# A change to a kernel

A Trainium2 kernel in raw Bass. Each change is traced through the code before it is run; then its result is given, and at the end why.

## The inputs

From the reference program:

~~~python
kernel_name = 'mk_xattn_ffn_d1_seqx_r8_17efa5'
~~~

The reference program's inputs, by name, type and shape:

~~~text
x: float32 [32, 64, 512]
ctx_4096: float32 [32, 64, 512]
L0_xattn_Wq: float32 [64, 64]
L0_xattn_bq: float32 [64]
L0_xattn_Wk: float32 [64, 64]
L0_xattn_bk: float32 [64]
L0_xattn_Wv: float32 [64, 64]
L0_xattn_bv: float32 [64]
L0_xattn_Wo: float32 [64, 64]
L0_xattn_bo: float32 [64]
L0_ffn_qweight: int32 [64, 512]
L0_ffn_qzeros: int32 [4, 64]
L0_ffn_scales: float16 [4, 512]
L0_ffn_g_idx: int32 [512]
L0_ffn_bias: float16 [512]
~~~

## The kernel

This version passes the check below. Parts that the changes do not touch are left out, as marked.

~~~python
from contextlib import ExitStack
import concourse.bass as bass
from concourse import mybir
F32 = mybir.dt.float32
BF16 = mybir.dt.bfloat16
F16 = mybir.dt.float16
I32 = mybir.dt.int32
ALU = mybir.AluOpType
ACT = mybir.ActivationFunctionType
AX = mybir.AxisListType
P = 128
B, C, T = 32, 64, 512
H, WIN = 8, 16
HD = C // H
HH = H // 2
PAIRS = 2
NB = 2 * PAIRS
STEPS = B // NB
QB = 16
KB = 32
NU = T // QB
LEFT = WIN // 2
TP = (NU - 1) * QB + KB
OCT = 8
NQ = NU // 4
SLOTS = 8
GROUPS, IN_F, OUT_F = 4, 512, 512
NIB = 8
KC = IN_F // P
EPS = 1e-5
MASKED = -1e30
SUM_LAG, NORM_LAG = 1, 2
TURN_LAG, REST_LAG, VALUE_LAG = 4, 5, 6
S_BANKS = 3
LEVELS = 5
LAST_ON_BANK = {0: 6, 1: 7, 2: 5}
class Step:
    def __init__(self, i, k):
        self.i, self.k = i, k
        self.par = k % 2
    def after(self, per, event=0):
        return self.i * (2 * per) + (self.k * per + event + 1)
    def before(self, per):
        return self.i * (2 * per) + self.k * per
    def shift(self, d):
        return Step(self.i, self.k + d)
def run_steps(eng, step):
    step(Step(0, 0), False, False, True, True)
    step(Step(0, 1), False, True, True, True)
    with eng.Fori(0, (STEPS - 4) // 2) as i:
        step(Step(i, 2), True, True, True, True)
        step(Step(i, 3), True, True, True, True)
    step(Step(0, STEPS - 2), True, True, True, True)
    step(Step(0, STEPS - 1), True, True, True, False)
    step(Step(0, STEPS), True, True, False, False)
    step(Step(0, STEPS + 1), True, False, False, False)
def lagged(s, lag, cur, done, at):
    if s >= lag:
        return [(at, s - lag)] if cur else []
    return [(at.shift(-1), s - lag + SLOTS)] if done else []
def build(nc, x, ctx_in, wq, bq, wk, bk, wv, bv, wo, bo, qweight, qzeros, scales, g_idx, bias, out):
# ... lines 62 to 64 left out
    with ExitStack() as es:
        def sb(name, shape, dt=F32):
            return es.enter_context(nc.sbuf_tensor(name, shape, dt))
        def ps(name):
            return es.enter_context(nc.psum_tensor(name, [P, 512], F32))
        def sem(name):
            return es.enter_context(nc.semaphore(name))
        x_sb = sb("x_sb", [P, PAIRS, T])
        c_sb = sb("c_sb", [P, PAIRS, T])
# ... lines 74 to 76 left out
        xn = sb("xn", [P, PAIRS, T])
        q32 = sb("q32", [P, T])
        k32 = sb("k32", [P, T])
        q_parts = sb("q_parts", [P, 2, PAIRS, T], F16)
        k_parts = [sb(f"k_parts{i}", [P, 2, PAIRS, TP], F16) for i in range(2)]
        q_diag = [sb(f"q_diag{i}", [P, 2 * PAIRS * NU, H, QB], F16) for i in range(2)]
        v32 = sb("v32", [P, 2, TP])
        vt32 = sb("vt32", [P, 2 * NU * KB])
        v_parts = sb("v_parts", [P, 2, 2 * NU * KB], F16)
        v_diag = sb("v_diag", [P, 2 * 2, NU, HH, NB, HD], F16)
        row_max = sb("row_max", [P, S_BANKS, 16], BF16)
        probs = sb("probs", [P, NU // OCT, OCT, NB, KB])
# ... lines 89 to 91 left out
        pt = sb("pt", [P, 2, 2, 4, P], F16)
        att = sb("att", [P, NQ, 2, 64])
        xr_sb = sb("xr_sb", [P, PAIRS, T])
        x1 = sb("x1", [P, PAIRS, T])
        stats2 = sb("stats2", [P, PAIRS, 6])
        mean_var2 = sb("mean_var2", [P, PAIRS, 2])
        rstd2 = sb("rstd2", [P, PAIRS])
# ... lines 99 to 104 stand in the diff
        ff16 = sb("ff16", [P, PAIRS, T], F16)
        ffb = sb("ffb", [P, T], F16)
        wq_t = sb("wq_t", [P, P])
        wk_t = sb("wk_t", [P, P])
        wv_t = sb("wv_t", [P, P])
        wo_t = sb("wo_t", [P, 4, P])
        bq_sb = sb("bq_sb", [P, 1])
        bk_sb = sb("bk_sb", [P, 1])
        bv_sb = sb("bv_sb", [P, 2])
        bo_sb = sb("bo_sb", [P, 1])
        bias_sb = sb("bias_sb", [P, OUT_F], F16)
        ident = sb("ident", [P, P])
        ident16 = sb("ident16", [P, P], F16)
        minus_ident = sb("minus_ident", [P, P], BF16)
        row_pick = sb("row_pick", [P, P], BF16)
        window = sb("window", [P, 16, KB], BF16)
# ... lines 121 to 164 stand in the diff
        xr_in = sem("xr_in")
        stored = [sem(f"stored{i}") for i in range(PAIRS)]
        half_ready = sem("half_ready")
        x_stats = sem("x_stats")
        x_var = sem("x_var")
        x_rstd = sem("x_rstd")
        x1_stats = sem("x1_stats")
# ... lines 172 to 200 left out
        x1_ready = sem("x1_ready")
        x2_ready = sem("x2_ready")
        x2_main = sem("x2_main")
        x2_rest = sem("x2_rest")
        ft_done = sem("ft_done")
        ft_out = sem("ft_out")
        ff_done = sem("ff_done")
# ... lines 208 to 214 stand in the diff
            return view[bass.ds(at.i * 2 + at.k, 1), :, :, :].rearrange("n p q t -> (n p) q t")
        def bank_of_probs(k):
            return probs[:, k // 2, :, k % 2:NB:2, :]
        def half_of_blocks(tile, part):
            n = NU // 2 * KB
            return tile.rearrange("p (f c) -> p f c", f=2)[:, :, part * n:(part + 1) * n]
        def of_head(q, h):
            rows = slice(h * NB * HD, (h + 1) * NB * HD)
            return (att[rows, q, :, :].rearrange("p f (u t) -> p (f u) t", t=QB),
                    ps_o[rows, :].rearrange("p (a h t) -> p a h t", h=HH, t=QB)[:, :, h, :])
# ... lines 225 to 238 stand in the diff
            def store(at):
# ... lines 240 to 277 stand in the diff
                    load(Step(i, k))
                    load_residual(Step(i, k - 2))
                    store(Step(i, k - 3))
            load(Step(0, STEPS - 1))
            load_residual(Step(0, STEPS - 3))
            store(Step(0, STEPS - 4))
            load_residual(Step(0, STEPS - 2))
            store(Step(0, STEPS - 3))
            load_residual(Step(0, STEPS - 1))
            store(Step(0, STEPS - 2))
            store(Step(0, STEPS - 1))
            for pr in range(PAIRS):
# ... lines 290 to 301 stand in the diff
            def root(at, mv, var_done, rs, rs_done):
                pool.wait_ge(var_done, at.after(2, 1))
                pool.tensor_tensor(rs[:, :], mv[:, :, 1], eps[:, :], ALU.add).then_inc(rs_done, 1)
                pool.wait_ge(rs_done, at.after(2, 0))
                pool.tensor_tensor(rs[:, :], rs[:, :], minus_half[:, :], ALU.pow).then_inc(rs_done, 1)
            def rest_of_q(at, pr):
                pool.wait_ge(q_out, at.after(2, pr))
                if pr == 0:
                    pool.wait_ge(q_diag_ready, at.before(2))
                pool.tensor_tensor(q_parts[:, 1, pr, :], q32[:, :], q_parts[:, 0, pr, :],
                                   ALU.subtract).then_inc(q_rest, 1)
            def rest_of_k(at, pr):
                pool.wait_ge(k_out, at.after(2, pr))
                real = slice(LEFT, LEFT + T)
                pool.tensor_tensor(k_parts[at.par][:, 1, pr, real], k32[:, :],
                                   k_parts[at.par][:, 0, pr, real], ALU.subtract).then_inc(k_rest, 1)
            def rest_of_v(at, part):
                pool.wait_ge(v_main, at.after(2, part))
                pool.tensor_tensor(half_of_blocks(v_parts[:, 1, :], part), half_of_blocks(vt32[:, :], part),
                                   half_of_blocks(v_parts[:, 0, :], part), ALU.subtract).then_inc(v_rest, 1)
            def sum_rows(at, k):
                pool.wait_ge(exped, at.after(8, k))
                src, width, lo = bank_of_probs(k), KB // 2, 0
                for level in range(LEVELS):
# ... lines 326 to 328 left out
                    if level == LEVELS - 1:
                        if at.k > 0 or k >= 2:
                            pool.wait_ge(inverted, at.before(8) + k - 1)
                        dst = row_sum[:, k % 2, :].unsqueeze(2)
# ... lines 333 to 337 left out
                    pool.tensor_tensor(dst, a, b, ALU.add).then_inc(summing, 1)
                    lo += width
                    width //= 2
            def normalise(at, k):
# ... lines 342 to 344 left out
                pool.tensor_tensor(src, src, inv.unsqueeze(3).broadcast_to([P, OCT, PAIRS, KB]),
                                   ALU.mult).then_inc(normed, 1)
            def step(at, done2, done, cur, nxt):
                for s in range(SLOTS):
                    if nxt and s == 1:
                        root(at.shift(1), mean_var, x_var, rstd, x_rstd)
                    for st, k in lagged(s, SUM_LAG, cur, done, at):
                        sum_rows(st, k)
                    for st, k in lagged(s, NORM_LAG, cur, done, at):
                        normalise(st, k)
                    if done and s == 7:
                        root(at.shift(-1), mean_var2, x1_var, rstd2, x1_rstd)
                    if cur and s in (0, 6):
# ... lines 358 to 360 left out
                    if nxt and s in (4, 5):
                        rest_of_k(at.shift(1), s - 4)
            root(Step(0, 0), mean_var, x_var, rstd, x_rstd)
            for pr in range(PAIRS):
                rest_of_q(Step(0, 0), pr)
                rest_of_k(Step(0, 0), pr)
# ... lines 367 to 373 stand in the diff
                    act.wait_ge(q_rest, at.before(2) + pr)
                if at.k > 0 and pr == 0:
                    act.wait_ge(q_diag_ready, at.before(2))
                act.activation(q32[:, :], ps_m[0][:, :], ACT.Identity, bias=bq_sb[:, 0:1])
                act.activation(q_parts[:, 0, pr, :], ps_m[0][:, :], ACT.Identity,
                               bias=bq_sb[:, 0:1]).then_inc(q_out, 1)
            def k_taken_out(at, pr):
# ... lines 381 to 383 left out
                act.activation(k32[:, :], ps_m[1][:, :], ACT.Identity, bias=bk_sb[:, 0:1])
                act.activation(k_parts[at.par][:, 0, pr, LEFT:LEFT + T], ps_m[1][:, :], ACT.Identity,
                               bias=bk_sb[:, 0:1]).then_inc(k_out, 1)
            def v_half_out(at, half):
                act.wait_ge(v_done, at.after(2, half))
                act.wait_ge(vt_ready, at.before(2))
                act.activation(v32[:, half, LEFT:LEFT + T], ps_m[half][:, :], ACT.Identity,
                               bias=bv_sb[:, half:half + 1]).then_inc(v_out, 1)
            def main_of_v(at, part):
# ... lines 393 to 396 left out
                act.activation(half_of_blocks(v_parts[:, 0, :], part), half_of_blocks(vt32[:, :], part),
                               ACT.Copy).then_inc(v_main, 1)
            def exp_bank(at, k):
# ... lines 400 to 402 left out
                act.activation(bank_of_probs(k),
                               ps_s[k % S_BANKS][:, :].rearrange("p (u q w) -> p u q w", q=PAIRS, w=KB),
                               ACT.Exp, scale=float(HD) ** -0.5).then_inc(exped, 1)
            def main_of_probs(at, q):
# ... lines 407 to 409 left out
                act.activation(pt[:, q % 2, 0, :, :],
                               ps_t[q % 2][:, :].rearrange("p (u c) -> p u c", c=P), ACT.Copy).then_inc(p_main, 1)
            def take_out(at, q):
# ... lines 413 to 415 left out
                for h in range(HH):
                    op = act.activation(*of_head(q, h), ACT.Copy)
                op.then_inc(att_ready, 1)
            def main_of_x2(at, pr):
# ... lines 420 to 422 left out
                act.activation(x2_parts[:, pr, 0, :], x2[:, pr, :], ACT.Copy).then_inc(x2_main, 1)
            def x2_turned_out(at, pr):
# ... lines 425 to 427 left out
                act.activation(x2t[:, pr, :], ps_m[pr][:, :].bitcast(F16), ACT.Copy).then_inc(ft_out, 1)
            def ffn_out(at, pr):
# ... lines 430 to 432 left out
                act.activation(ff16[:, pr, :], ps_m[pr][:, :], ACT.Copy).then_inc(ff_out, 1)
            def step(at, done2, done, cur, nxt):
                for s in range(SLOTS):
# ... lines 436 to 438 left out
                    if cur and s in (0, 2):
# ... lines 440 to 451 left out
                    if cur:
                        exp_bank(at, s)
                    for st, q in lagged(s, TURN_LAG, cur, done, at):
                        main_of_probs(st, q)
                    for st, q in lagged(s, VALUE_LAG, cur, done, at):
                        take_out(st, q)
            for pr in range(PAIRS):
                q_taken_out(Step(0, 0), pr)
# ... lines 460 to 529 stand in the diff
                dve.wait_ge(stats_done, at.after(2, 1))
                dve.memset(gate[:, :], 0.0)
                for pr in range(PAIRS):
                    dve.bn_aggr(mv[:, pr, :], st[:, pr, :]).then_inc(var_done, 1)
            def normed_rows(at, src, dst, mv, rs, ready):
                for pr in range(PAIRS):
                    dve.tensor_scalar(dst[:, pr, :], src[:, pr, :], mv[:, pr, 0:1], rs[:, pr:pr + 1],
                                      ALU.subtract, ALU.mult).then_inc(ready, 1)
# ... lines 538 to 546 left out
            def q_diagonals(at, pr):
# ... lines 548 to 551 left out
                dst = q_diag[at.par][:, :, :, :].rearrange("p (a q u) h t -> p a q u h t", a=2, q=PAIRS)
                for h in range(H):
                    op = dve.tensor_scalar(dst[:, :, pr, :, h, :], src, head_of_row[:, h:h + 1], None, ALU.mult)
                op.then_inc(q_diag_ready, 1)
            def turn_v(at, half):
                dve.wait_ge(v_out, at.after(2, half))
                if half == 0:
                    dve.wait_ge(v_rest, at.before(2))
                keys = v32[:, half, :]
                src = bass.AP(keys.tensor, keys.offset, [keys.ap[0], [QB, NU], [1, KB]])
                dst = vt32[:, half * NU * KB:(half + 1) * NU * KB].rearrange("p (u c) -> p u c", c=KB)
                dve.transpose(dst, src).then_inc(vt_ready, 1)
            def v_diagonals(at, part, batches):
# ... lines 565 to 567 left out
                blocks = slice(part * NU // 2, (part + 1) * NU // 2)
                src = v_parts[:, :, :].rearrange("p a (f u h c) -> p (a f) u h c", f=2, h=HH, c=HD)[:, :, blocks]
                for b in batches:
                    op = dve.tensor_scalar(v_diag[:, :, blocks, :, b, :], src, batch_of_row[:, b:b + 1], None, ALU.mult)
                if batches[-1] == NB - 1:
                    op.then_inc(v_diag_ready, 1)
            def maxima(at, k):
                dve.wait_ge(scored, at.after(8, k))
                dve.tensor_reduce(row_max[:, k % S_BANKS, :],
                                  ps_s[k % S_BANKS][:, :].rearrange("p (c w) -> p c w", w=KB),
# ... lines 578 to 583 left out
            def rest_of_probs(at, q):
                dve.wait_ge(p_main, at.after(8, q))
                dve.tensor_tensor(pt[:, q % 2, 1, :, :], ps_t[q % 2][:, :].rearrange("p (u c) -> p u c", c=P),
                                  pt[:, q % 2, 0, :, :], ALU.subtract).then_inc(p_rest, 1)
            def residual(at, pr):
# ... lines 589 to 592 left out
                dve.scalar_tensor_tensor(x1[:, pr, :], ps_m[pr][:, :], bo_sb[:, 0:1], xr_sb[:, pr, :],
                                         ALU.add, ALU.add).then_inc(x1_ready, 1)
            def moments_x1(at, pr):
                dve.wait_ge(x1_ready, at.after(2, pr))
                statistics(pr, x1, stats2, x1_stats)
                if pr == PAIRS - 1:
                    aggregate(at, stats2, x1_stats, mean_var2, x1_var)
            def norm_x1(at):
                dve.wait_ge(x1_rstd, at.after(2, 1))
                normed_rows(at, x1, x2, mean_var2, rstd2, x2_ready)
            def rest_of_x2(at, pr):
                dve.wait_ge(x2_main, at.after(2, pr))
                dve.wait_ge(x2_ready, at.after(2, pr))
                dve.tensor_tensor(x2_parts[:, pr, 1, :], x2[:, pr, :], x2_parts[:, pr, 0, :],
                                  ALU.subtract).then_inc(x2_rest, 1)
            def outputs(at, pr):
                dve.wait_ge(ff_out, at.after(2, pr))
                dve.wait_ge(out_ready, at.before(2) + pr)
# ... lines 611 to 616 stand in the diff
                        maxima(at, s)
                    for st, q in lagged(s, REST_LAG, cur, done, at):
                        rest_of_probs(st, q)
                    for st, k in lagged(s, SUM_LAG, cur, done, at):
# ... lines 621 to 626 stand in the diff
                    if nxt and s == 1:
                        norm_x(at.shift(1))
                    if done and s in (0, 1):
                        v_diagonals(at.shift(-1), 1, (range(0, 1), range(1, NB))[s])
                    if cur and s in (2, 3):
                        v_diagonals(at, 0, (range(0, 2), range(2, NB))[s - 2])
# ... lines 633 to 635 left out
                        q_diagonals(at.shift(1), s - 4)
                    if done and s in (6, 7):
                        residual(at.shift(-1), s - 6)
                        moments_x1(at.shift(-1), s - 6)
                    if nxt and s in (6, 7):
                        turn_v(at.shift(1), s - 6)
# ... lines 642 to 649 stand in the diff
            turn_v(first, 1)
# ... lines 651 to 673 stand in the diff
                if at.k > 2:
                    pe.wait_ge(ff_out, at.shift(-3).after(2, pr))
            def project_q(at, pr):
                pe.wait_ge(xn_ready, at.after(2, pr))
                if pr == 0:
                    bank_free(at, 0)
                else:
                    pe.wait_ge(q_out, at.after(2, 0))
                pe.matmul(ps_m[0][:, :], wq_t[:, :], xn[:, pr, :], start=True, stop=True).then_inc(q_done, 1)
            def project_k(at, pr):
# ... lines 684 to 688 left out
                pe.matmul(ps_m[1][:, :], wk_t[:, :], c_sb[:, pr, :], start=True, stop=True).then_inc(k_done, 1)
            def project_v(at, half):
                pe.wait_ge(k_out if half else q_out, at.after(2, 1))
                for pr in range(PAIRS):
                    last = pe.matmul(ps_m[half][pr * 64:pr * 64 + 64, :], wv_t[:, half * 64:half * 64 + 64],
                                     c_sb[:, pr, :], start=True, stop=True)
                last.then_inc(v_done, 1)
            def scores(at, k):
                octet, side = k // 2, k % 2
                bank = ps_s[k % S_BANKS]
# ... lines 699 to 705 left out
                rows = slice(side * 64, side * 64 + 64)
                pe.matmul(bank[:, :], row_pick[rows, :],
                          window[rows, :, :].rearrange("p c w -> p (c w)"),
                          start=True, stop=False, skip_group_check=True)
                for u in range(OCT):
                    for pr in range(PAIRS):
                        blk = octet * OCT + u
                        cell = (u * PAIRS + pr) * KB
                        for qp, kp in ((0, 0), (0, 1), (1, 0)):
                            last = pe.matmul(bank[:, cell:cell + KB],
                                             q_diag[at.par][rows, (qp * PAIRS + pr) * NU + blk, :, :]
                                             .rearrange("p h t -> p (h t)"),
                                             k_parts[at.par][rows, kp, pr, blk * QB:blk * QB + KB],
                                             start=False, stop=False, skip_group_check=True)
                last.then_inc(scored, 1)
            def shift_scores(at, k):
                pe.wait_ge(maxed, at.after(8, k))
                pe.matmul(ps_s[k % S_BANKS][:, :].rearrange("p (c w) -> p c w", w=KB), minus_ident[:, :],
                          row_max[:, k % S_BANKS, :].unsqueeze(2).broadcast_to([P, 16, KB]),
                          start=False, stop=True, skip_group_check=True).then_inc(shifted, 1)
            def turn_probs(at, q):
# ... lines 727 to 732 stand in the diff
                                        ident[:, :])
                last.then_inc(turned, 1)
            def values(at, q):
                if q in (0, NQ // 2):
                    pe.wait_ge(v_diag_ready, at.after(2, q // (NQ // 2)))
                pe.wait_ge(p_rest, at.after(8, q))
                if at.k > 0 or q > 0:
                    pe.wait_ge(att_ready, at.before(8) + q)
                for half in range(2):
                    for j in range(4):
                        cell = (half * 4 + j) * 64
                        terms = ((0, 0), (0, 1), (1, 0))
                        for n, (vp, pp) in enumerate(terms):
                            last = pe.matmul(ps_o[:, cell:cell + 64],
                                             v_diag[:, vp * 2 + half, 4 * q + j, :, :, :]
                                             .rearrange("p h b c -> p (h b c)"),
                                             pt[:, q % 2, pp, j, half * 64:half * 64 + 64],
                                             start=n == 0, stop=n == len(terms) - 1)
                last.then_inc(valued, 1)
            def project_out(at, pr, nxt):
# ... lines 753 to 757 left out
                for half in range(2):
                    last = pe.matmul(ps_m[pr][:, :], wo_t[:, 2 * pr + half, :],
                                     att[:, :, half, :], start=half == 0, stop=half == 1)
                last.then_inc(wo_done, 1)
            def turn_x2(at, pr):
                pe.wait_ge(x2_rest, at.after(2, pr))
                for part in range(2):
                    for c in range(KC):
                        n = part * KC + c
                        last = pe.transpose(ps_m[pr][:, :].bitcast(F16)[:, n * P:(n + 1) * P],
                                            x2_parts[:, pr, part, c * P:(c + 1) * P], ident16[:, :])
                last.then_inc(ft_done, 1)
            def feed_forward(at, pr):
                pe.wait_ge(ft_out, at.after(2, pr))
                for n in range(2 * KC):
                    last = pe.matmul(ps_m[pr][:, :], x2t[:, pr, n * P:(n + 1) * P], w_ffn[:, n % KC, :],
                                     start=n == 0, stop=n == 2 * KC - 1)
                last.then_inc(ff_done, 1)
            def step(at, done2, done, cur, nxt):
                for s in range(SLOTS):
                    for st, q in lagged(s, VALUE_LAG, cur, done, at):
                        values(st, q)
                    if cur:
                        shift_scores(at, s)
                    for st, q in lagged(s, TURN_LAG, cur, done, at):
                        turn_probs(st, q)
                    if cur and s < SLOTS - 1:
# ... lines 785 to 790 stand in the diff
                    if done2 and s in (1, 2):
                        feed_forward(at.shift(-2), s - 1)
                    if nxt and s in (2, 3):
                        project_q(at.shift(1), s - 2)
                    if nxt and s in (3, 4):
                        project_k(at.shift(1), s - 3)
                    if nxt and s in (4, 5):
                        project_v(at.shift(1), s - 4)
# ... lines 799 to 812 stand in the diff
def kernel(**inputs):
    import numpy as _np
    import concourse.bacc as _bacc
    from concourse import mybir as _mybir
    from concourse.bass_utils import run_bass_kernel_spmd as _run
    nc = _bacc.Bacc("TRN2", target_bir_lowering=False, num_devices=1)
    arrays, args = {}, []
    for name in _INS:
        a = _np.ascontiguousarray(inputs[name])
        arrays[f"in_{name}"] = a
        args.append(nc.dram_tensor(f"in_{name}", a.shape, _mybir.dt.from_np(a.dtype), kind="ExternalInput").ap())
    result = nc.dram_tensor("result", (B, C, T), F32, kind="ExternalOutput").ap()
# ... lines 825 to 827 left out
~~~

## The check

Each version is built for the chip and then run in the instruction-level simulator with its race detector on. The run must end, and the outputs must be finite and agree with the reference within bounds. A version can fail by a data race, a semaphore race, a deadlock, NaN or inf, wrong values, a read of memory that it has not written, or a refusal by the build. The simulator fills memory that was never written with NaN and refuses most reads of bytes that still belong to an earlier tile. The race detector takes semaphore waits and drains, with what follows from them, as order. Queue order serves between TensorE's matmuls and transposes, except in the row-tile case below; on another engine it does not order a compute instruction's write after an earlier compute instruction's read, whatever the distance. It also counts as data races, when nothing orders them, two engines on one PSUM bank and 32-partition quadrant, reads included; two matmuls from different row tiles of one tiling mode into one bank and quadrant; and two Pool instructions in which different Q7 cores both read or both write the same 16 partitions, the cores being counted from each operand's start partition. A wait on an engine's compute instruction covers its earlier compute instructions. Most reads of SBUF or PSUM bytes last written under another tensor's name are refused, padding included.

## Change 1, to the kernel above

~~~diff
--- before.py
+++ after.py
@@ -99,6 +99,7 @@
         minus_half = sb("minus_half", [P, PAIRS])
         eps = sb("eps", [P, PAIRS])
         gate = sb("gate", [P, 1])
+        shift_i = sb("shift_i", [P, 1], I32)
         x2 = sb("x2", [P, PAIRS, T])
         x2_parts = sb("x2_parts", [P, PAIRS, 2, T], F16)
         x2t = sb("x2t", [P, PAIRS, 2 * KC * P], F16)
@@ -121,44 +122,43 @@
         head_of_row = sb("head_of_row", [P, H])
         batch_of_row = sb("batch_of_row", [P, NB])
         w_ffn = sb("w_ffn", [P, KC, OUT_F], F16)
+        early = att[:, :, :, :].rearrange("p q f t -> p (q f t)")
+        wq_in, wk_in, wv_in = (early[:, n * P:(n + 1) * P] for n in range(3))
+        wo_in = early[:, 3 * P:7 * P].rearrange("p (n c) -> p n c", c=P)
+        w_rows = ff16[:, :, :].rearrange("p q t -> p (q t)").bitcast(F32).rearrange("p (n c) -> p n c", c=C)
         scratch = v_diag[:, :, :, :, :, :].rearrange("p a u h b c -> p (a u h b c)")
-        early = probs[:, :, :, :, :].rearrange("p o u b w -> p (o u b w)")
-        wq_in, wk_in, wv_in = (early[:, n * P:(n + 1) * P] for n in range(3))
-        wo_in = early[:, 4 * P:8 * P].rearrange("p (n c) -> p n c", c=P)
-        def carve(at, n, dt):
-            size = {I32: 2, F32: 2, F16: 1}[dt]
-            return scratch[:, at:at + n * size].bitcast(dt)
-        part_i = carve(0, 4, I32)
-        part_f = carve(8, 4, F32)
-        col_i = carve(16, P, I32)
-        col_f = carve(16 + 256, P, F32)
-        t_i = carve(16 + 512, P, I32)
-        t_f = carve(16 + 768, P, F32)
-        lo_f = carve(16 + 1024, KB, F32)
-        hi_f = carve(16 + 1088, KB, F32)
-        shift_i = carve(16 + 1152, 2, I32)
-        word_i = carve(2048, KC * OUT_F, I32)
-        nib_i = carve(2048 + 4096, KC * OUT_F, I32)
-        z_in = carve(2048 + 8192, OUT_F // NIB, I32)
-        z_i = carve(2048 + 8192 + 128, OUT_F, I32)
-        g_i = carve(2048 + 9216 + 256, IN_F, I32)
-        g_f = carve(2048 + 10240 + 256, IN_F, F32)
-        gneg_f = carve(2048 + 11264 + 256, IN_F, F32)
-        q4_in = q_diag[1][:, :, :, :].rearrange("p a b c -> p (a b c)")
-        nib_f = q4_in[:, 0:2 * KC * OUT_F].bitcast(F32)
-        lev_h = q4_in[:, 4096:4096 + KC * OUT_F]
-        z_h = q4_in[:, 8192:8192 + OUT_F]
-        s_h = q4_in[:, 8704:8704 + OUT_F]
-        hot_h = q4_in[:, 9216:9216 + IN_F]
+        taken = [0]
+        def carve(n, dt):
+            taken[0] += 2 * n
+            return scratch[:, taken[0] - 2 * n:taken[0]].bitcast(dt)
+        part_i, part_f = carve(4, I32), carve(4, F32)
+        col_i, col_f = carve(P, I32), carve(P, F32)
+        t_i, t_f = carve(P, I32), carve(P, F32)
+        lo_f, hi_f = carve(KB, F32), carve(KB, F32)
+        z_in, z_i = carve(OUT_F // NIB, I32), carve(OUT_F, I32)
+        g_i, g_f, gneg_f = carve(IN_F, I32), carve(IN_F, F32), carve(IN_F, F32)
+        words = [(x1, x2)[c // 2][:, c % 2, :].bitcast(I32) for c in range(KC)]
+        nib_f = [xr_sb[:, n, :] for n in range(2)]
+        lev_h, z_h, s_h, hot_h = (x2t[:, n // 2, (n % 2) * 512:(n % 2) * 512 + 512] for n in range(4))
         ps_s = [ps(f"ps_s{i}") for i in range(S_BANKS)]
         ps_t = [ps(f"ps_t{i}") for i in range(2)]
         ps_o = ps("ps_o")
         ps_m = [ps(f"ps_m{i}") for i in range(2)]
-        setup_loaded = sem("setup_loaded")
-        setup_zeroed = sem("setup_zeroed")
+        weights_in = sem("weights_in")
+        biases_in = sem("biases_in")
+        ffn_in = sem("ffn_in")
+        words_in = sem("words_in")
+        zeroed = sem("zeroed")
         iotas = sem("iotas")
+        ident_ready = sem("ident_ready")
         consts = sem("consts")
-        setup_pe = sem("setup_pe")
+        consts_ready = sem("consts_ready")
+        tables = sem("tables")
+        tables_ready = sem("tables_ready")
+        dequant = sem("dequant")
+        spread = sem("spread")
+        laid = sem("laid")
+        w_turned = sem("w_turned")
         wt_copied = sem("wt_copied")
         x_in = sem("x_in")
         c_in = sem("c_in")
@@ -208,7 +208,7 @@
         ff_out = sem("ff_out")
         ffb_ready = sem("ffb_ready")
         out_ready = sem("out_ready")
-        N_LOADS = 2 * (2 + 2 + 4) + 6 + 2 * NB + 1 + KC + 3
+        N_FFN_LOADS = 4
         def x_row(at, view):
             if isinstance(at.i, int):
                 return view[2 * at.i + at.k]
@@ -225,14 +225,18 @@
         block = es.enter_context(nc.Block())
         @block.sync
         def _(sp):
-            def load(at):
+            def load_x(at):
                 if at.k > 0:
                     sp.wait_ge(xn_ready, at.before(2))
                 sp.dma_start(x_sb[:, :, :], x_row(at, x_v)).then_inc(x_in, 16)
+            def load_c(at):
                 if at.k > 0:
                     sp.wait_ge(k_done, at.before(2))
                     sp.wait_ge(v_done, at.before(2))
                 sp.dma_start(c_sb[:, :, :], x_row(at, ctx_v)).then_inc(c_in, 16)
+            def load(at):
+                load_x(at)
+                load_c(at)
             def load_residual(at):
                 sp.wait_ge(x1_ready, at.before(2))
                 sp.dma_start(xr_sb[:, :, :], x_row(at, x_v)).then_inc(xr_in, 16)
@@ -240,38 +244,32 @@
                 for pr in range(PAIRS):
                     sp.wait_ge(out_ready, at.after(2, pr))
                     sp.dma_start(x_row(at, out_v)[:, pr, :], x1[:, pr, :]).then_inc(stored[pr], 16)
-            load(Step(0, 0))
-            sp.wait_ge(setup_zeroed, 4)
-            for b in range(2):
-                r = slice(b * C, (b + 1) * C)
-                sp.dma_start(wq_in[r, r], wq).then_inc(setup_loaded, 16)
-                sp.dma_start(wk_in[r, r], wk).then_inc(setup_loaded, 16)
-                for half in range(2):
-                    rows = slice(half * 64 + b * 32, half * 64 + b * 32 + 32)
-                    sp.dma_start(wv_in[rows, r], wv[half * 32:half * 32 + 32, :]).then_inc(setup_loaded, 16)
-                    for pr in range(PAIRS):
-                        cols = wo_in[r, 2 * pr + half, :].rearrange("p (h b c) -> p h b c", h=HH, b=NB)
-                        sp.dma_start(cols[:, :, 2 * pr + b, :],
-                                     wo[:, half * 32:half * 32 + 32].rearrange("o (h c) -> o h c", c=HD)
-                                     ).then_inc(setup_loaded, 16)
-            for b in range(2):
-                r = slice(b * C, (b + 1) * C)
-                sp.dma_start(bq_sb[r, :], bq.unsqueeze(1)).then_inc(setup_loaded, 16)
-                sp.dma_start(bk_sb[r, :], bk.unsqueeze(1)).then_inc(setup_loaded, 16)
-                sp.dma_start(bo_sb[r, :], bo.unsqueeze(1)).then_inc(setup_loaded, 16)
-            for b in range(NB):
-                for half in range(2):
-                    sp.dma_start(bv_sb[b * 32:b * 32 + 32, half:half + 1],
-                                 bv[half * 32:half * 32 + 32].unsqueeze(1)).then_inc(setup_loaded, 16)
-            sp.dma_start(bias_sb[:, :], bias.unsqueeze(0).broadcast_to([P, OUT_F])).then_inc(setup_loaded, 16)
+            def twice(w):
+                return w.unsqueeze(0).broadcast_to([2, C, w.shape[1]])
+            load_x(Step(0, 0))
+            sp.dma_start(w_rows[:, 0, :], twice(wq)).then_inc(weights_in, 16)
+            sp.dma_start(w_rows[:, 1, :], twice(wk)).then_inc(weights_in, 16)
+            for half in range(2):
+                sp.dma_start(w_rows[half * 64:half * 64 + 64, 2, :],
+                             wv[half * 32:half * 32 + 32, :].unsqueeze(0).broadcast_to([2, 32, C])
+                             ).then_inc(weights_in, 16)
+            sp.dma_start(w_rows[:, 3, :], twice(wo)).then_inc(weights_in, 16)
+            load_c(Step(0, 0))
+            for tile, vector in ((bq_sb, bq), (bk_sb, bk), (bo_sb, bo)):
+                sp.dma_start(tile[:, :], twice(vector.unsqueeze(1))).then_inc(biases_in, 16)
+            for half in range(2):
+                sp.dma_start(bv_sb[:, half:half + 1], bv[half * 32:half * 32 + 32].unsqueeze(1).unsqueeze(0)
+                             .broadcast_to([NB, 32, 1])).then_inc(biases_in, 16)
+            sp.dma_start(z_in[0:GROUPS, :], qzeros).then_inc(ffn_in, 16)
+            sp.dma_start(s_h[0:GROUPS, :], scales).then_inc(ffn_in, 16)
+            sp.dma_start(g_i[0:GROUPS, :], g_idx.unsqueeze(0).broadcast_to([GROUPS, IN_F])).then_inc(ffn_in, 16)
+            sp.dma_start(bias_sb[:, :], bias.unsqueeze(0).broadcast_to([P, OUT_F])).then_inc(ffn_in, 16)
             for c in range(KC):
-                words = qweight[c * 16:(c + 1) * 16, :].unsqueeze(1).broadcast_to([16, NIB, OUT_F])
-                sp.dma_start(word_i[:, c * OUT_F:(c + 1) * OUT_F], words).then_inc(setup_loaded, 16)
-            sp.dma_start(z_in[0:GROUPS, :], qzeros).then_inc(setup_loaded, 16)
-            sp.dma_start(s_h[0:GROUPS, :], scales).then_inc(setup_loaded, 16)
-            sp.dma_start(g_i[0:GROUPS, :], g_idx.unsqueeze(0).broadcast_to([GROUPS, IN_F])).then_inc(setup_loaded, 16)
+                rows = qweight[c * 16:(c + 1) * 16, :].unsqueeze(1).broadcast_to([16, NIB, OUT_F])
+                sp.dma_start(words[c], rows).then_inc(words_in, 16)
             load(Step(0, 1))
             load(Step(0, 2))
+            sp.wait_ge(dequant, 5 * KC)
             load_residual(Step(0, 0))
             with sp.Fori(0, (STEPS - 4) // 2) as i:
                 for k in (3, 4):
@@ -290,12 +288,10 @@
                 sp.wait_ge(stored[pr], 16 * STEPS)
         @block.gpsimd
         def _(pool):
-            for tile in (wq_in, wk_in, wv_in):
-                pool.memset(tile[:, :], 0.0).then_inc(setup_zeroed, 1)
-            pool.memset(wo_in[:, :, :], 0.0).then_inc(setup_zeroed, 1)
             pool.iota(part_i[:, 0:1], pattern=[[0, 1]], base=0, channel_multiplier=1).then_inc(iotas, 1)
             pool.iota(col_i[:, :], pattern=[[1, P]], base=0, channel_multiplier=0).then_inc(iotas, 1)
             pool.iota(t_i[:, :], pattern=[[0, H], [1, QB]], base=0, channel_multiplier=0).then_inc(iotas, 1)
+            pool.memset(early[:, :], 0.0).then_inc(zeroed, 1)
             pool.memset(minus_half[:, :], -0.5).then_inc(half_ready, 1)
             pool.memset(eps[:, :], EPS).then_inc(half_ready, 1)
             pool.wait_ge(half_ready, 2)
@@ -367,7 +363,30 @@
             run_steps(pool, step)
         @block.scalar
         def _(act):
-            act.wait_ge(setup_loaded, 16 * N_LOADS)
+            def lay_out(tile, n, rows, b):
+                return act.activation(tile[rows, b * C:(b + 1) * C], w_rows[rows, n, :], ACT.Copy)
+            act.wait_ge(weights_in, 16 * 5)
+            act.wait_ge(zeroed, 1)
+            for n, tile in enumerate((wq_in, wk_in)):
+                for b in range(2):
+                    op = lay_out(tile, n, slice(b * C, (b + 1) * C), b)
+                op.then_inc(laid, 1)
+            for half in range(2):
+                for b in range(2):
+                    op = lay_out(wv_in, 2, slice(half * 64 + b * 32, half * 64 + b * 32 + 32), b)
+            op.then_inc(laid, 1)
+            for n, tile in enumerate((wq_t, wk_t, wv_t)):
+                act.wait_ge(w_turned, n + 1)
+                act.activation(tile[:, :], ps_s[n][:, 0:P], ACT.Copy).then_inc(wt_copied, 1)
+            for b in range(2):
+                rows = slice(b * C, (b + 1) * C)
+                for pr in range(PAIRS):
+                    cols = wo_in[rows, 2 * pr:2 * pr + 2, :].rearrange("p f (h b c) -> p f h b c", b=NB, c=HD)
+                    op = act.activation(cols[:, :, :, 2 * pr + b, :],
+                                        w_rows[rows, 3, :].rearrange("p (f h c) -> p f h c", f=2, c=HD),
+                                        ACT.Copy)
+            op.then_inc(laid, 1)
+            act.wait_ge(biases_in, 16 * 5)
             def q_taken_out(at, pr):
                 act.wait_ge(q_done, at.after(2, pr))
                 if not (at.k == 0 and pr == 0):
@@ -460,70 +479,17 @@
                 k_taken_out(Step(0, 0), pr)
             v_half_out(Step(0, 0), 0)
             v_half_out(Step(0, 0), 1)
+            act.wait_ge(w_turned, 4)
+            act.activation(wo_t[:, :, :], ps_t[1][:, :].rearrange("p (n c) -> p n c", c=P),
+                           ACT.Copy).then_inc(wt_copied, 1)
             run_steps(act, step)
         @block.vector
         def _(dve):
-            done = [0]
-            def in_order(instruction):
-                done[0] += 1
-                instruction.then_inc(consts, 1)
-                dve.wait_ge(consts, done[0])
-            for par in range(2):
-                in_order(dve.memset(k_parts[par][:, :, :, :], 0.0))
-            in_order(dve.memset(v32[:, :, :], 0.0))
-            dve.wait_ge(iotas, 3)
-            in_order(dve.tensor_scalar(part_i[:, 1:2], part_i[:, 0:1], 63, None, ALU.bitwise_and))
-            in_order(dve.tensor_scalar(part_i[:, 2:3], part_i[:, 1:2], 3, None, ALU.logical_shift_right))
-            in_order(dve.tensor_scalar(part_i[:, 3:4], part_i[:, 0:1], 5, None, ALU.logical_shift_right))
-            in_order(dve.tensor_scalar(shift_i[:, 0:1], part_i[:, 0:1], 7, 2, ALU.bitwise_and,
-                                       ALU.logical_shift_left))
-            in_order(dve.tensor_scalar(shift_i[:, 1:2], part_i[:, 0:1], 31, 3, ALU.bitwise_and,
-                                       ALU.logical_shift_right))
-            in_order(dve.tensor_copy(part_f[:, :], part_i[:, :]))
-            in_order(dve.tensor_copy(col_f[:, :], col_i[:, :]))
-            in_order(dve.tensor_copy(t_f[:, :], t_i[:, :]))
-            in_order(dve.tensor_scalar(ident[:, :], col_f[:, :], part_f[:, 0:1], None, ALU.is_equal))
-            in_order(dve.tensor_scalar(minus_ident[:, :], ident[:, :], -1.0, None, ALU.mult))
-            in_order(dve.tensor_copy(ident16[:, :], ident[:, :]))
-            in_order(dve.tensor_scalar(row_pick[:, :], t_f[:, :], part_f[:, 1:2], None, ALU.is_equal))
-            in_order(dve.tensor_scalar(head_of_row[:, :], col_f[:, 0:H], part_f[:, 2:3], None, ALU.is_equal))
-            in_order(dve.tensor_scalar(batch_of_row[:, :], col_f[:, 0:NB], part_f[:, 3:4], None, ALU.is_equal))
-            in_order(dve.tensor_scalar(t_f[:, 0:KB], col_f[:, 0:KB], part_f[:, 1:2], None, ALU.subtract))
-            in_order(dve.tensor_scalar(lo_f[:, :], t_f[:, 0:KB], 0.0, MASKED, ALU.is_lt, ALU.mult))
-            in_order(dve.tensor_scalar(hi_f[:, :], t_f[:, 0:KB], float(WIN - 1), MASKED, ALU.is_gt, ALU.mult))
-            in_order(dve.tensor_tensor(lo_f[:, :], lo_f[:, :], hi_f[:, :], ALU.add))
-            in_order(dve.tensor_copy(window[:, :, :], lo_f[:, :].unsqueeze(1).broadcast_to([P, 16, KB])))
-            dve.wait_ge(setup_loaded, 16 * N_LOADS)
-            in_order(dve.tensor_copy(part_f[:, 0:1], part_i[:, 0:1]))
-            zi = z_i[0:GROUPS, :].rearrange("g (w j) -> g w j", j=NIB)
-            for j in range(NIB):
-                in_order(dve.tensor_scalar(zi[:, :, j], z_in[0:GROUPS, :], 4 * j, 15,
-                                           ALU.logical_shift_right, ALU.bitwise_and))
-            in_order(dve.tensor_copy(z_h[0:GROUPS, :], z_i[0:GROUPS, :]))
-            g, neg = g_f[0:GROUPS, :], gneg_f[0:GROUPS, :]
-            in_order(dve.tensor_copy(g, g_i[0:GROUPS, :]))
-            in_order(dve.tensor_scalar(neg, g, 0.0, float(GROUPS), ALU.is_lt, ALU.mult))
-            in_order(dve.tensor_tensor(g, g, neg, ALU.add))
-            in_order(dve.tensor_scalar(g, g, 0.0, float(GROUPS - 1), ALU.max, ALU.min))
-            in_order(dve.tensor_scalar(hot_h[0:GROUPS, :], g, part_f[0:GROUPS, 0:1], None, ALU.is_equal))
-            hot_at = done[0]
-            in_order(dve.tensor_tensor(nib_i[:, :], word_i[:, :],
-                                       shift_i[:, 0:1].broadcast_to([P, KC * OUT_F]),
-                                       ALU.logical_shift_right))
-            in_order(dve.tensor_scalar(nib_i[:, :], nib_i[:, :], 15, None, ALU.bitwise_and))
-            in_order(dve.tensor_copy(nib_f[:, :], nib_i[:, :]))
-            for c in range(KC):
-                cols = slice(c * OUT_F, (c + 1) * OUT_F)
-                dve.wait_ge(setup_pe, 2 * c + 1)
-                in_order(dve.tensor_tensor(lev_h[:, cols], nib_f[:, cols], ps_t[0][:, :], ALU.subtract))
-                dve.wait_ge(setup_pe, 2 * c + 2)
-                in_order(dve.tensor_tensor(w_ffn[:, c, :], lev_h[:, cols], ps_t[1][:, :], ALU.mult))
-            dve.wait_ge(setup_pe, 2 * KC + 1)
-            for n, tile in enumerate((wq_t, wk_t, wv_t)):
-                dve.tensor_copy(tile[:, :], ps_m[0][:, n * P:(n + 1) * P]).then_inc(wt_copied, 1)
-            dve.wait_ge(setup_pe, 2 * KC + 2)
-            dve.tensor_copy(wo_t[:, :, :], ps_m[1][:, :].rearrange("p (n c) -> p n c", c=P)).then_inc(wt_copied, 1)
-            assert hot_at == HOT_AT, hot_at
+            counts = {}
+            def in_order(signal, instruction):
+                counts[signal.name] = counts.get(signal.name, 0) + 1
+                instruction.then_inc(signal, 1)
+                dve.wait_ge(signal, counts[signal.name])
             def statistics(pr, src, st, stats_done):
                 dve.bn_stats(st[:, pr, :], src[:, pr, :]).then_inc(stats_done, 1)
             def aggregate(at, st, stats_done, mv, var_done):
@@ -611,6 +577,16 @@
                 dve.tensor_tensor(ffb[:, :], ff16[:, pr, :], bias_sb[:, :], ALU.add).then_inc(ffb_ready, 1)
                 dve.wait_ge(ffb_ready, at.after(2, pr))
                 dve.tensor_tensor(x1[:, pr, :], x1[:, pr, :], ffb[:, :], ALU.add).then_inc(out_ready, 1)
+            def dequantise(c):
+                in_order(dequant, dve.tensor_tensor(words[c], words[c],
+                                                    shift_i[:, 0:1].broadcast_to([P, OUT_F]),
+                                                    ALU.logical_shift_right))
+                in_order(dequant, dve.tensor_scalar(words[c], words[c], 15, None, ALU.bitwise_and))
+                in_order(dequant, dve.tensor_copy(nib_f[c % 2], words[c]))
+                dve.wait_ge(spread, 2 * c + 1)
+                in_order(dequant, dve.tensor_tensor(lev_h, nib_f[c % 2], ps_t[0][:, :], ALU.subtract))
+                dve.wait_ge(spread, 2 * c + 2)
+                in_order(dequant, dve.tensor_tensor(w_ffn[:, c, :], lev_h, ps_t[1][:, :], ALU.mult))
             def step(at, done2, done, cur, nxt):
                 for s in range(SLOTS):
                     if cur:
@@ -621,6 +597,8 @@
                         invert(st, k)
                     if nxt and s == 0:
                         moments_x(at.shift(1))
+                    if cur and not done and s < KC:
+                        dequantise(s)
                     if done2 and s == 0:
                         rest_of_x2(at.shift(-2), 0)
                         rest_of_x2(at.shift(-2), 1)
@@ -642,8 +620,55 @@
                     if done and s == 7:
                         norm_x1(at.shift(-1))
             first = Step(0, 0)
+            dve.wait_ge(iotas, 3)
+            in_order(consts, dve.tensor_scalar(part_i[:, 1:2], part_i[:, 0:1], 63, None, ALU.bitwise_and))
+            in_order(consts, dve.tensor_scalar(part_i[:, 2:3], part_i[:, 1:2], 3, None,
+                                               ALU.logical_shift_right))
+            in_order(consts, dve.tensor_scalar(part_i[:, 3:4], part_i[:, 0:1], 5, None,
+                                               ALU.logical_shift_right))
+            in_order(consts, dve.tensor_copy(part_f[:, :], part_i[:, :]))
+            in_order(consts, dve.tensor_copy(col_f[:, :], col_i[:, :]))
+            in_order(ident_ready, dve.tensor_scalar(ident[:, :], col_f[:, :], part_f[:, 0:1], None,
+                                                    ALU.is_equal))
             moments_x(first)
+            in_order(consts, dve.tensor_scalar(head_of_row[:, :], col_f[:, 0:H], part_f[:, 2:3], None,
+                                               ALU.is_equal))
+            in_order(consts, dve.tensor_scalar(batch_of_row[:, :], col_f[:, 0:NB], part_f[:, 3:4], None,
+                                               ALU.is_equal))
+            in_order(consts, dve.tensor_copy(t_f[:, :], t_i[:, :]))
+            in_order(consts, dve.tensor_scalar(row_pick[:, :], t_f[:, :], part_f[:, 1:2], None, ALU.is_equal))
             norm_x(first)
+            in_order(consts, dve.tensor_scalar(minus_ident[:, :], ident[:, :], -1.0, None, ALU.mult))
+            in_order(consts, dve.tensor_copy(ident16[:, :], ident[:, :]))
+            in_order(consts, dve.tensor_scalar(t_f[:, 0:KB], col_f[:, 0:KB], part_f[:, 1:2], None,
+                                               ALU.subtract))
+            in_order(consts, dve.tensor_scalar(lo_f[:, :], t_f[:, 0:KB], 0.0, MASKED, ALU.is_lt, ALU.mult))
+            in_order(consts, dve.tensor_scalar(hi_f[:, :], t_f[:, 0:KB], float(WIN - 1), MASKED, ALU.is_gt,
+                                               ALU.mult))
+            in_order(consts, dve.tensor_tensor(lo_f[:, :], lo_f[:, :], hi_f[:, :], ALU.add))
+            in_order(consts, dve.tensor_copy(window[:, :, :],
+                                             lo_f[:, :].unsqueeze(1).broadcast_to([P, 16, KB])))
+            for edge in (slice(0, LEFT), slice(LEFT + T, TP)):
+                in_order(consts, dve.memset(v32[:, :, edge], 0.0))
+                for par in range(2):
+                    in_order(consts, dve.memset(k_parts[par][:, :, :, edge], 0.0))
+            in_order(consts_ready, dve.tensor_scalar(shift_i[:, :], part_i[:, 0:1], 7, 2, ALU.bitwise_and,
+                                                     ALU.logical_shift_left))
+            dve.wait_ge(ffn_in, 16 * N_FFN_LOADS)
+            zi = z_i[0:GROUPS, :].rearrange("g (w j) -> g w j", j=NIB)
+            for j in range(NIB):
+                in_order(tables, dve.tensor_scalar(zi[:, :, j], z_in[0:GROUPS, :], 4 * j, 15,
+                                                   ALU.logical_shift_right, ALU.bitwise_and))
+            in_order(tables, dve.tensor_copy(z_h[0:GROUPS, :], z_i[0:GROUPS, :]))
+            g, neg = g_f[0:GROUPS, :], gneg_f[0:GROUPS, :]
+            in_order(tables, dve.tensor_copy(g, g_i[0:GROUPS, :]))
+            in_order(tables, dve.tensor_scalar(neg, g, 0.0, float(GROUPS), ALU.is_lt, ALU.mult))
+            in_order(tables, dve.tensor_tensor(g, g, neg, ALU.add))
+            in_order(tables, dve.tensor_scalar(g, g, 0.0, float(GROUPS - 1), ALU.max, ALU.min))
+            in_order(tables_ready, dve.tensor_scalar(hot_h[0:GROUPS, :], g, part_f[0:GROUPS, 0:1], None,
+                                                     ALU.is_equal))
+            dve.wait_ge(biases_in, 16 * 5)
+            dve.wait_ge(words_in, 16 * KC)
             q_diagonals(first, 0)
             q_diagonals(first, 1)
             turn_v(first, 0)
@@ -651,23 +676,24 @@
             run_steps(dve, step)
         @block.tensor
         def _(pe):
-            pe.wait_ge(consts, HOT_AT)
-            for c in range(KC):
+            def turn_weight(bank, n, tile):
+                return pe.transpose(bank[:, n * P:(n + 1) * P], tile, ident[:, :])
+            pe.wait_ge(ident_ready, 1)
+            for n, tile in enumerate((wq_in, wk_in, wv_in)):
+                pe.wait_ge(laid, n + 1)
+                turn_weight(ps_s[n], 0, tile).then_inc(w_turned, 1)
+            def spread_groups(c):
                 hot = hot_h[0:GROUPS, c * P:(c + 1) * P]
-                if c:
-                    pe.wait_ge(consts, HOT_AT + 3 + 2 * (c - 1) + 1)
-                pe.matmul(ps_t[0][:, :], hot, z_h[0:GROUPS, :], start=True, stop=True).then_inc(setup_pe, 1)
-                if c:
-                    pe.wait_ge(consts, HOT_AT + 3 + 2 * (c - 1) + 2)
-                pe.matmul(ps_t[1][:, :], hot, s_h[0:GROUPS, :], start=True, stop=True).then_inc(setup_pe, 1)
-            pe.wait_ge(setup_loaded, 16 * N_LOADS)
-            for n, tile in enumerate((wq_in, wk_in, wv_in)):
-                last = pe.transpose(ps_m[0][:, n * P:(n + 1) * P], tile[:, :], ident[:, :])
-            last.then_inc(setup_pe, 1)
-            for n in range(4):
-                last = pe.transpose(ps_m[1][:, n * P:(n + 1) * P], wo_in[:, n, :], ident[:, :])
-            last.then_inc(setup_pe, 1)
-            pe.wait_ge(wt_copied, 4)
+                if c == 0:
+                    pe.wait_ge(tables_ready, 1)
+                else:
+                    pe.wait_ge(dequant, 5 * c - 1)
+                pe.matmul(ps_t[0][:, :], hot, z_h[0:GROUPS, :], start=True, stop=True).then_inc(spread, 1)
+                if c == 0:
+                    pe.wait_ge(wt_copied, 4)
+                else:
+                    pe.wait_ge(dequant, 5 * c)
+                pe.matmul(ps_t[1][:, :], hot, s_h[0:GROUPS, :], start=True, stop=True).then_inc(spread, 1)
             def bank_free(at, pr):
                 if at.k > 0:
                     pe.wait_ge(v_out, at.shift(-1).after(2, pr))
@@ -727,6 +753,8 @@
                 pe.wait_ge(normed, at.after(8, 2 * (q // 2) + 1))
                 if at.k > 0 or q >= 2:
                     pe.wait_ge(p_rest, at.before(8) + q - 1)
+                else:
+                    pe.wait_ge(dequant, 5 * KC)
                 for j in range(4):
                     last = pe.transpose(ps_t[q % 2][:, j * P:(j + 1) * P],
                                         probs[:, q // 2, 4 * (q % 2) + j, :, :].rearrange("p b w -> p (b w)"),
@@ -785,6 +813,8 @@
                         scores(at, s + 1)
                     if nxt and s == SLOTS - 1:
                         scores(at.shift(1), 0)
+                    if cur and not done and s < KC:
+                        spread_groups(s)
                     if done2 and s == 0:
                         turn_x2(at.shift(-2), 0)
                         turn_x2(at.shift(-2), 1)
@@ -799,14 +829,19 @@
                     if done and s in (5, 6):
                         project_out(at.shift(-1), s - 5, nxt)
             first = Step(0, 0)
+            pe.wait_ge(wt_copied, 3)
             for pr in range(PAIRS):
                 project_q(first, pr)
                 project_k(first, pr)
             project_v(first, 0)
             project_v(first, 1)
+            pe.wait_ge(laid, 4)
+            for n in range(4):
+                last = turn_weight(ps_t[1], n, wo_in[:, n, :])
+            last.then_inc(w_turned, 1)
+            pe.wait_ge(consts_ready, 1)
             scores(first, 0)
             run_steps(pe, step)
-HOT_AT = 3 + 19 + 1 + NIB + 1 + 5
 _INS = ['x', 'ctx_4096', 'L0_xattn_Wq', 'L0_xattn_bq', 'L0_xattn_Wk', 'L0_xattn_bk', 'L0_xattn_Wv', 'L0_xattn_bv',
         'L0_xattn_Wo', 'L0_xattn_bo', 'L0_ffn_qweight', 'L0_ffn_qzeros', 'L0_ffn_scales', 'L0_ffn_g_idx',
         'L0_ffn_bias']
~~~

### Trace

1. Hunks in order.
- `shift_i` becomes its own [P,1] I32 tensor.
- Aliases move: `early` (wq_in, wk_in, wv_in, wo_in) onto `att`, `w_rows` onto `ff16`, `words` onto x1/x2, `nib_f` onto xr_sb, lev_h/z_h/s_h/hot_h onto x2t, the rest carved from v_diag. New semaphores.
- `N_FFN_LOADS = 4`.
- SP: `load` split; broadcast weight and bias loads; `wait_ge(dequant, 5 * KC)` before the first residual load.
- Pool: one memset of `early` (`zeroed`).
- ACT: lays out weights, copies ps_s[0..2] into wq_t/wk_t/wv_t, later ps_t[1] into wo_t.
- DVE: `in_order` per semaphore; `dequantise(s)` in step 0, slots 0-3; prologue reordered; only edges of v32 and k_parts zeroed.
- PE: weight transposes into ps_s[n] and ps_t[1]; `spread_groups(s)` in step 0; `dequant` wait in `turn_probs`; `HOT_AT` removed.

2. Shapes. `att` holds 8·2·64 = 1024 fp32; wo_in ends at 7·128 = 896. ff16 holds 1024 F16 = 512 F32, so w_rows is [P,8,64], slots 0-3 used. Carved total: 2·(8+512+64+64+512+1536) = 5392 F16, far below v_diag's 4·32·4·4·8 = 16384; every offset is even, so I32/F32 views start on 4 bytes. x2t is [P,2,1024]: four views of 512 F16. All fit.

3. DMA counts. weights_in: wq, wk, two wv, wo = 5, waited as `16 * 5`. biases_in: 3+2 = 5. ffn_in: 4. words_in: 4. Each wait is for the full total, so no partial count meets it. Element counts: `twice(wq)` [2,64,64] into [128,64]; wv [2,32,64] into 64 partitions; bv [4,32,1] into 128.

4. ACT layout. It waits weights_in 80 and `zeroed` 1 before writing `early`. wv rows start at 0, 32, 64, 96, the same partitions in and out. `laid` reaches 1, 2, 3, then 4 after wo. PE waits ident_ready 1 and laid n+1, writes ps_s[n]; ACT waits w_turned n+1 and reads that bank while PE writes another. The wo copy: `cols[:, :, :, 2*pr+b, :]` is [64,2,4,8], source `p (f h c)` is [64,2,4,8]; f plays the old `half`, giving the old layout. Off-diagonal cells come from the memset.

5. PE prologue. `wt_copied` 3 precedes project_q and also frees ps_s[0..2] before `scores(first, 0)`. ps_t[1] is written after laid 4, w_turned goes to 4; ACT waits for 4 after `v_half_out(…,1)`, and PE reaches that transpose after project_v, which needs only k_out/q_out from earlier ACT work. No cycle. ps_t[1] is next written by `spread_groups(0)` behind `wt_copied, 4`.

6. Do `att` and `ff16` get overwritten early? First `take_out` (slot 6) is on ACT after its wait on w_turned 4, which covers the PE reads of all `early` views. ff16 is written in `ffn_out` by ACT, the engine that read w_rows: chain laid 4 → PE → ff_done; the wait in `ffn_out` is left out (lines 430-432) and untouched.

7. Removed wait `setup_loaded` on ACT, DVE and PE, and `HOT_AT` on PE. Biases: ACT and DVE wait biases_in 80; bias_sb is under ffn_in 64 on DVE. ident, ident16, minus_ident, row_pick, window: all precede the `consts_ready` instruction, which PE waits for before `scores`.

8. Question: are the edge memsets ordered against ACT writes of k_parts and v32? ACT writes `LEFT:LEFT + T` = 8..519; the memsets cover 0..7 and 520..527 (TP = 31·16+32 = 528). In F16 the border lies at byte 16 and 1040 of a 1056-byte row; the bytes are disjoint. Pool's `rest_of_k` uses the same `real` slice. Readers of the edges: `turn_v` on DVE after the `in_order` waits, `scores` after consts_ready. The interior is written before reading by `k_taken_out`, `rest_of_k` and `v_half_out`.

9. dequant/spread by hand. Per c, dequant rises 5c+1..5c+5. c=0: PE waits tables_ready 1, writes ps_t[0] (spread 1), DVE waits 1 and reads; ps_t[1] likewise with spread 2. c=1: PE waits dequant 4 (the ps_t[0] read of c=0), then 5 (the ps_t[1] read). c=3: waits 14 and 15; final value 20. While DVE reads ps_t[0], PE writes ps_t[1]: different banks. The condition `cur and not done` holds only for `step(Step(0, 0), False, False, True, True)`.

10. Deadlock in step 0? PE slot s: shift_scores(s) needs maxima(s), then scores(s+1), spread(s) needing dequantise(s-1). DVE slot s: maxima(s), invert(s-1), moments_x, then dequantise(s) needing spread(s). invert needs exp(s-1) and Pool sums, which follow shift_scores(s-1). PE project_q at slot 2 needs norm_x at DVE slot 1, after dequantise(1), whose spread is at PE slot 1. c=0's `wt_copied, 4` comes from ACT's prologue. SP blocks on dequant 20 after `load(Step(0, 2))`, whose waits on step-1 xn_ready, k_done, v_done do not need SP's later loads; words are issued before `load(Step(0, 1))`. Every wait points backward in slot order.

11. ps_t reuse. `turn_probs` q=0,1 of step 0 (slots 4, 5) waits dequant 20, after the last DVE reads of both banks, and DVE's spread-2 wait chains ACT's wo_t read. ACT's `main_of_probs` starts after `turned`.

12. Alias lifetimes. words in x1/x2: later writers are DVE `residual`, `norm_x1` and `outputs`, behind DVE's own wait on dequant 20. nib_f in xr_sb: SP waits dequant 20 before the DMA. nib_f[0] is rewritten at c=2 after the `in_order` wait on the c=0 read; lev_h likewise. x2t: ACT writes it in step 2 after PE `turn_x2`, which follows PE's dequant-20 wait and its own spread matmuls; the ACT wait itself is left out (425-427). v_diag scratch: `v_diagonals` first writes at slot 2 of step 0; remaining scratch readers are DVE prologue instructions, all waited. shift_i is read until slot 3, and it no longer lives in v_diag. z_h, s_h, hot_h sit in x2t, not v_diag. The views keep their tensor's name, so no foreign-name read arises.

13. `part_f[0:GROUPS, 0:1]` is copied once from part_i and never altered, so the dropped second copy changes nothing. w_ffn is complete at dequant 20, long before `feed_forward`, and PE has waited for 20. Operands: in-place I32 shift with two SBUF inputs from partition 0; one PSUM input per tensor_tensor; ACT reads PSUM as fp32. The Trainium skill, "PSUM — Partial Sum Buffer", allows at most one PSUM tensor input on VectorE, which holds.

14. Pool. The memset of `early` follows iotas into v_diag scratch, a different tensor, all starting at partition 0. iotas are read after `wait_ge(iotas, 3)`.

15. No fault found. The riskiest new access is the spread matmul into ps_t[1] after ACT's wo_t copy and between DVE reads, closed by `pe.wait_ge(wt_copied, 4)` and `pe.wait_ge(dequant, 5 * c)`. Several waits in left-out lines remain unseen. The forecast is a pass.

Verdict before the run: it passes the check (chance of passing: 72 in 100).

### Result

The version passed the check.

## Why change 1 passed

A near version failed with a data race:

~~~text
PsumBankConflict: PSUM bank conflict (core 0): Activation READ(ps_t0) and the earlier PE WRITE(ps_t0) both use PSUM bank 3, partitions 0-31, and nothing orders them: the earlier instruction is PE instruction #2 and engine Activation is only synchronized with PE instructions through #1.
Prior Instruction I-3111 :  PE Matmult wait:S[laid]>=2 out=[dt.float32@ps_t0_set+128:[[512, 128], [1, 128]]] in=[dt.float32@ident_set:[[128, 128], [1, 128]], dt.float32@att_set+128:[[1024, 128], [1, 128]]] start_tensor_calc=True stop_tensor_calc=True is_transpose=True tile_size=(128, 128) tile_position=(0, 0)  update:S[w_turned]++1
[cut]
~~~

From that version to this one:

~~~diff
--- before.py
+++ after.py
@@ -378,5 +378,5 @@
             for n, tile in enumerate((wq_t, wk_t, wv_t)):
                 act.wait_ge(w_turned, n + 1)
-                act.activation(tile[:, :], ps_t[0][:, n * P:(n + 1) * P], ACT.Copy).then_inc(wt_copied, 1)
+                act.activation(tile[:, :], ps_s[n][:, 0:P], ACT.Copy).then_inc(wt_copied, 1)
             for b in range(2):
                 rows = slice(b * C, (b + 1) * C)
@@ -682,5 +682,5 @@
             for n, tile in enumerate((wq_in, wk_in, wv_in)):
                 pe.wait_ge(laid, n + 1)
-                turn_weight(ps_t[0], n, tile).then_inc(w_turned, 1)
+                turn_weight(ps_s[n], 0, tile).then_inc(w_turned, 1)
             def spread_groups(c):
                 hot = hot_h[0:GROUPS, c * P:(c + 1) * P]
~~~

The easiest place to break is the new prologue, where PE transposes the three weights while ACT copies each one out. ACT waits only `act.wait_ge(w_turned, n + 1)`, so its copy of weight 0 is ordered after PE's first transpose and not after the second. This version holds because each transpose has its own bank: `turn_weight(ps_s[n], 0, tile)` is read as `ps_s[n][:, 0:P]`, and `pe.wait_ge(wt_copied, 3)` keeps the later `scores` writes off those banks until all three copies finish.

The near version packed all three into `ps_t[0]` at columns `n * P`. Its message names I-3111, the transpose with `wait:S[laid]>=2` writing `ps_t0_set+128`, as PE instruction #2, with ACT synchronized only through #1. That fits the n = 0 copy, which reads columns 0-127 while PE writes 128-255 of bank 3.

The rule comes from the message and from the Trainium skill, "PSUM — Partial Sum Buffer": two engines on one bank and quadrant collide even at disjoint columns, so the guard goes by bank. The kernel before the change also packed three transposes into `ps_m[0]`, but its copies waited for `setup_pe, 2 * KC + 1`, raised by the last transpose. Behaviour on a chip is not run.

The trace in hindsight. Step 4 decided it: ACT "reads that bank while PE writes another", with step 5's `wt_copied` 3 freeing ps_s[0..2].

Step 8 holds, its "1056-byte row" being one segment of `TP` elements: F16 `k_parts` has four such 1056-byte segments per partition, a 4224-byte row. The disjointness holds.

 

Step 15 named the spread matmul into ps_t[1] as riskiest; the near run failed at the weight transposes instead. Steps 6 and 12 rested on left-out waits in `ffn_out` and `x2_turned_out`; the pass settles them for the simulator only.

To carry over. When a change lets one engine copy PE results out of PSUM piece by piece, check whether the next PE write lands in the same bank and quadrant. Disjoint columns do not separate them: each piece needs its own bank or quadrant, or the copy must wait for the last write, or the next write must wait for the copy.
